# Rescheduling the history-digit preparation (`scale_raw` on ScalarE, `mask_digits` on VectorE) within a tile, and reordering the VectorE prologue around `mapq`

A Trainium2 kernel in raw Bass, reviewed for correctness before it was run.

## The reference

~~~python
import numpy as np
import jax
import jax.numpy as jnp
def _softmax(x, axis=-1):
    return jax.nn.softmax(x, axis=axis)
def _gelu(x):
    return jax.nn.gelu(x, approximate=True)
def _silu(x):
    return jax.nn.silu(x)
def _sigmoid(x):
    return jax.nn.sigmoid(x)
def _layernorm(x, axis=-1, eps=1e-05):
    m = jnp.mean(x, axis=axis, keepdims=True)
    v = jnp.var(x, axis=axis, keepdims=True)
    return (x - m) / jnp.sqrt(v + eps)
def _scatter_add(tgt, idx, src, axis=0):
    return tgt.at[idx].add(src)
def _segment_sum(src, seg, n):
    return jax.ops.segment_sum(src, seg, n)
kernel_name = 'mk_rec_standalone_d1_rec_r8_b88c2e'
def setup_inputs(seed: int=0):
    np.random.seed(seed)
    _w = jnp.asarray
    def _rec_inputs():
        import jax
        import jax.numpy as jnp
        _rk = jax.random.key(seed)
        r_user = jax.random.randint(jax.random.fold_in(_rk, 1), (2048, 1), 16, 49993, jnp.int32)
        r_item = jnp.stack([jax.random.randint(jax.random.fold_in(jax.random.fold_in(_rk, 2), 0), (2048,), 1, 1000, jnp.int32), jax.random.randint(jax.random.fold_in(jax.random.fold_in(_rk, 2), 1), (2048,), 1, 1000, jnp.int32), jax.random.randint(jax.random.fold_in(jax.random.fold_in(_rk, 2), 2), (2048,), 0, 1000, jnp.int32)], axis=1)
        r_rec_his = jax.random.randint(jax.random.fold_in(_rk, 3), (2048, 200, 3), 0, 1000, jnp.int32)
        return (r_user, r_item, r_rec_his)
    r_user, r_item, r_rec_his = _rec_inputs()
    def _L0_rec_setup():
        import jax, jax.numpy as jnp
        import numpy as np
        B, L = (256, 200)
        D_FEAT = 32
        E = 3 * D_FEAT
        U = 64
        HID_ATT = 36
        H1, H2 = (200, 80)
        V_USER, V_ITEM = (6250, 1000)
        EPS = 1e-08
        def _dice(x, alpha, gamma, beta):
            mean = jnp.mean(x, axis=0, keepdims=True)
            var = jnp.var(x, axis=0, ddof=1, keepdims=True)
            xn = (x - mean) / jnp.sqrt(var + EPS) * gamma + beta
            p = jax.nn.sigmoid(xn)
            return alpha * (1.0 - p) * xn + p * xn
        key = jax.random.key(seed)
        ks = jax.random.split(key, 24)
        f = jax.random.normal
        inp = {'user': jax.random.randint(ks[0], (B, 1), 0, V_USER), 'item': jax.random.randint(ks[1], (B, 3), 0, V_ITEM), 'rec_his': jax.random.randint(ks[2], (B, L, 3), 0, V_ITEM), 'table_user': f(ks[3], (V_USER, U), dtype=jnp.float32) * 0.05, 'table_i1': f(ks[4], (V_ITEM, D_FEAT), dtype=jnp.float32) * 0.05, 'table_i2': f(ks[5], (V_ITEM, D_FEAT), dtype=jnp.float32) * 0.05, 'table_i3': f(ks[6], (V_ITEM, D_FEAT), dtype=jnp.float32) * 0.05, 'w_att1': f(ks[7], (HID_ATT, 4 * E), dtype=jnp.float32) * 0.05, 'b_att1': jnp.zeros((HID_ATT,), jnp.float32), 'w_att2': f(ks[8], (1, HID_ATT), dtype=jnp.float32) * 0.05, 'b_att2': jnp.zeros((1,), jnp.float32), 'w1': f(ks[9], (H1, 2 * E + U), dtype=jnp.float32) * 0.05, 'b1': jnp.zeros((H1,), jnp.float32), 'a1': f(ks[10], (H1,), dtype=jnp.float32) * 0.05, 'g1': jnp.ones((H1,), jnp.float32), 'be1': jnp.zeros((H1,), jnp.float32), 'w2': f(ks[11], (H2, H1), dtype=jnp.float32) * 0.05, 'b2': jnp.zeros((H2,), jnp.float32), 'a2': f(ks[12], (H2,), dtype=jnp.float32) * 0.05, 'g2': jnp.ones((H2,), jnp.float32), 'be2': jnp.zeros((H2,), jnp.float32), 'w3': f(ks[13], (1, H2), dtype=jnp.float32) * 0.05, 'b3': jnp.zeros((1,), jnp.float32)}
        return inp
    _L0_rec_all = _L0_rec_setup()
    _L0_rec_in = {k: v for k, v in _L0_rec_all.items() if k in ('table_user', 'table_i1', 'table_i2', 'table_i3', 'w_att1', 'b_att1', 'w_att2', 'b_att2', 'w1', 'b1', 'a1', 'g1', 'be1', 'w2', 'b2', 'a2', 'g2', 'be2', 'w3', 'b3')}
    del _L0_rec_all
    return {'r_user': r_user, 'r_item': r_item, 'r_rec_his': r_rec_his, 'L0_rec_table_user': _L0_rec_in['table_user'], 'L0_rec_table_i1': _L0_rec_in['table_i1'], 'L0_rec_table_i2': _L0_rec_in['table_i2'], 'L0_rec_table_i3': _L0_rec_in['table_i3'], 'L0_rec_w_att1': _L0_rec_in['w_att1'], 'L0_rec_b_att1': _L0_rec_in['b_att1'], 'L0_rec_w_att2': _L0_rec_in['w_att2'], 'L0_rec_b_att2': _L0_rec_in['b_att2'], 'L0_rec_w1': _L0_rec_in['w1'], 'L0_rec_b1': _L0_rec_in['b1'], 'L0_rec_a1': _L0_rec_in['a1'], 'L0_rec_g1': _L0_rec_in['g1'], 'L0_rec_be1': _L0_rec_in['be1'], 'L0_rec_w2': _L0_rec_in['w2'], 'L0_rec_b2': _L0_rec_in['b2'], 'L0_rec_a2': _L0_rec_in['a2'], 'L0_rec_g2': _L0_rec_in['g2'], 'L0_rec_be2': _L0_rec_in['be2'], 'L0_rec_w3': _L0_rec_in['w3'], 'L0_rec_b3': _L0_rec_in['b3']}
def reference(r_user, r_item, r_rec_his, L0_rec_table_user, L0_rec_table_i1, L0_rec_table_i2, L0_rec_table_i3, L0_rec_w_att1, L0_rec_b_att1, L0_rec_w_att2, L0_rec_b_att2, L0_rec_w1, L0_rec_b1, L0_rec_a1, L0_rec_g1, L0_rec_be1, L0_rec_w2, L0_rec_b2, L0_rec_a2, L0_rec_g2, L0_rec_be2, L0_rec_w3, L0_rec_b3):
    import jax
    import jax.numpy as jnp
    def _L0_rec_ref(user, item, rec_his, table_user, table_i1, table_i2, table_i3, w_att1, b_att1, w_att2, b_att2, w1, b1, a1, g1, be1, w2, b2, a2, g2, be2, w3, b3):
        import jax, jax.numpy as jnp
        import numpy as np
        B, L = (256, 200)
        D_FEAT = 32
        E = 3 * D_FEAT
        U = 64
        HID_ATT = 36
        H1, H2 = (200, 80)
        V_USER, V_ITEM = (6250, 1000)
        EPS = 1e-08
        def _dice(x, alpha, gamma, beta):
            mean = jnp.mean(x, axis=0, keepdims=True)
            var = jnp.var(x, axis=0, ddof=1, keepdims=True)
            xn = (x - mean) / jnp.sqrt(var + EPS) * gamma + beta
            p = jax.nn.sigmoid(xn)
            return alpha * (1.0 - p) * xn + p * xn
        user_emb = table_user[user[:, 0]]
        item_emb = jnp.concatenate([table_i1[item[:, 0]], table_i2[item[:, 1]], table_i3[item[:, 2]]], axis=1)
        ub = jnp.concatenate([table_i1[rec_his[:, :, 0]], table_i2[rec_his[:, :, 1]], table_i3[rec_his[:, :, 2]]], axis=2)
        mask = rec_his[:, :, 0] == 0
        q = jnp.broadcast_to(item_emb[:, None, :], ub.shape)
        att_in = jnp.concatenate([q, ub, q - ub, q * ub], axis=-1)
        h = att_in @ w_att1.T + b_att1
        score = (h @ w_att2.T + b_att2)[..., 0]
        score = jnp.where(mask, 0.0, score)
        browse = jnp.einsum('bl,ble->be', score, ub)
        feat = jnp.concatenate([item_emb, browse, user_emb], axis=-1)
        x = _dice(feat @ w1.T + b1, a1, g1, be1)
        x = _dice(x @ w2.T + b2, a2, g2, be2)
        x = jax.nn.sigmoid(x @ w3.T + b3)
        return x[:, 0]
    y = _L0_rec_ref(r_user, r_item, r_rec_his, L0_rec_table_user, L0_rec_table_i1, L0_rec_table_i2, L0_rec_table_i3, L0_rec_w_att1, L0_rec_b_att1, L0_rec_w_att2, L0_rec_b_att2, L0_rec_w1, L0_rec_b1, L0_rec_a1, L0_rec_g1, L0_rec_be1, L0_rec_w2, L0_rec_b2, L0_rec_a2, L0_rec_g2, L0_rec_be2, L0_rec_w3, L0_rec_b3)
    return y
_drawn_inputs = setup_inputs
def setup_inputs(seed=0):
    import zlib
    import numpy as np
    out = dict(_drawn_inputs(seed))
    spreads = {'L0_rec_b_att1': (0.0, 0.322),
     'L0_rec_b1': (0.0, 0.8),
     'L0_rec_g1': (1.0, 0.2),
     'L0_rec_be1': (0.0, 0.751),
     'L0_rec_b2': (0.0, 0.8),
     'L0_rec_g2': (1.0, 0.6),
     'L0_rec_be2': (0.0, 0.787)}
    factors = {'L0_rec_a1': 7.103, 'L0_rec_a2': 8.0}
    for name, (base, spread) in spreads.items():
        noise = np.random.default_rng([zlib.crc32(name.encode()), seed]).standard_normal(out[name].shape)
        drawn = base * np.exp(spread * noise) if base else spread * noise
        out[name] = jnp.asarray(drawn.astype(out[name].dtype))
    for name, factor in factors.items():
        out[name] = (out[name] * factor).astype(out[name].dtype)
    return out
~~~

## The kernel before

This version passed the check below.

Parts that the change does not touch are left out, as marked.

~~~python
from contextlib import ExitStack
import concourse.bass as bass
from concourse import mybir
F32 = mybir.dt.float32
BF16 = mybir.dt.bfloat16
FP16 = mybir.dt.float16
I32 = mybir.dt.int32
U32 = mybir.dt.uint32
ALU = mybir.AluOpType
ACT = mybir.ActivationFunctionType
AX = mybir.AxisListType
FEAT = (1, 2, 0)
def build(nc, r_user, r_item, r_his, table_user, table_i1, table_i2, table_i3, w_att1, b_att1,
          w_att2, b_att2, w1, b1, a1, g1, be1, w2, b2, a2, g2, be2, w3, b3, out):
    B, HIST, NF = r_his.shape
    V, D = table_i1.shape
    VU, DU = table_user.shape
    HID = w_att1.shape[0]
    H1, H2 = w1.shape[0], w2.shape[0]
    tables = (table_i1, table_i2, table_i3)
    E = NF * D
    EPS = 1e-8
    ROUND = 1.5 * 2.0 ** 23
    POS = HIST // 2
    POSP = 112
    HI, LO = 40, 25
    MID = LO // 2
    FAR = 2.0 ** 100
    HB = 8
    LP = LO + 1
    HJ, U, W = HB + NF * HI, NF * LP, NF * LO
    TILE, HALF = 128, 64
    TILES = B // TILE
    STEPS = 16
    SLOTS = 32
    PER = 16
    RING = 6
    CHUNK = 16
    CHUNKS = TILE // CHUNK
    HELD = 4
    MH = H1 // 2
    ROUNDS = ((0, 4), (4, 8), (8, 12), (12, 16), (16, 19), (19, 22), (22, 25))
    NR = len(ROUNDS)
    assert HI * LO == V and HJ <= 128 and STEPS * 8 == TILE and 2 * POS == HIST
    with ExitStack() as ctx:
        def sb(name, shape, dt=F32):
            return ctx.enter_context(nc.sbuf_tensor(name, shape, dt))
        def pb(name, shape, dt=F32):
            return ctx.enter_context(nc.psum_tensor(name, shape, dt))
        def sem(name):
            return ctx.enter_context(nc.semaphore(name))
# ... lines 52 to 119 left out
        x1_rows = nc.dram_tensor("x1_rows", [MH, 2, B], F32).ap()
# ... lines 121 to 212 left out
        FIN = ["finish", "layer1"]
        PARTS = 7
        FIN_SLOT = 9
        EVERY = {0: "item", 1: "query", 2: ("digit", 1, 1), 3: ("digit", 0, 1), FIN_SLOT + PARTS - 1: "finish",
                 FIN_SLOT + PARTS: "layer1", 19: "userT", 20: ("digit", 1, 0), 21: ("digit", 0, 0)}
        IN_FIRST = {s: w for s, w in EVERY.items() if w not in FIN}
        IN_LAST = {s: w for s, w in EVERY.items() if w not in ("item", "query", ("digit", 1, 0), ("digit", 0, 0))}
# ... lines 220 to 223 left out
        def tasks_start(t):
            if isinstance(t, int) and t == 0:
                return len(prologue)
            return (t - 1) * len(EVERY) + (len(prologue) + len(IN_FIRST))
        def task_before(t, slot):
            return tasks_start(t) + sorted(tasks_of(t)).index(slot)
        LAST_FIN = tasks_start(TILES - 1) + len(IN_LAST)
# ... lines 231 to 234 left out
        SPLIT_DONE = 3 * NR
        LAG = 5
        AHEAD = 2
        N_SMALL = 2 * NF + 1 + 3 + 8
        EARLY = 3
# ... lines 240 to 243 left out
        def _(sp):
# ... lines 245 to 294 left out
            def keep_x1(t):
                await_ge(task_copied, task_before(t + 1, FIN_SLOT + PARTS) + 1)
                sp.dma_start(x1_rows[:, :, bass.ds(t * TILE, TILE)], x1_tile[:, :, :]).then_inc(x1_out, 16)
            def tile(t, odd, last=False):
                for n in range(STEPS):
                    if n >= 14 and not last:
# ... lines 301 to 322 left out
            with sp.Fori(0, TILES // 2 - 1) as pair:
                for odd in (1, 0):
                    tile(pair * 2 + (2 - odd), odd)
            tile(TILES - 1, 1, last=True)
            sp.wait_ge(head_copied, 8)
            sp.dma_start(out.rearrange("(o b) -> o b", o=1), probs).then_inc(out_done, 16)
            sp.wait_ge(out_done, 16)
        @block.gpsimd
        def _(pool):
# ... lines 332 to 344 left out
            def gather_items(features):
                for j in features:
                    pool.indirect_dma_start(out=item_rows[:, j, :], out_offset=None, in_=tables[FEAT[j]],
                                            in_offset=bass.IndirectOffsetOnAxis(ap=ids_now[:, j:j + 1], axis=0)
                                            ).then_inc(item_rows_in, 16)
            def gather_users(t, made):
                pool.tensor_copy(ids_now[:, NF:NF + 1], ids_u[:, bass.ds(t, 1), NF:NF + 1].rearrange("p o f -> p (o f)")
                                 ).then_inc(ids_ready, 1)
                await_ge(ids_ready, made)
                pool.indirect_dma_start(out=user_rows[:, :], out_offset=None, in_=table_user,
                                        in_offset=bass.IndirectOffsetOnAxis(ap=ids_now[:, NF:NF + 1], axis=0)
                                        ).then_inc(user_rows_in, 16)
            def split(t, n):
# ... lines 358 to 376 left out
                pool.tensor_tensor(parts[:, p2, :, 2, :], twice(score_r[:, :]), parts[:, p2, :, 1, :], ALU.subtract
                                   ).then_inc(parts_ready, 1)
            def step(t, n, last=False):
                split(t, n)
                if n == 1 and not last:
                    await_ge(task_full, task_before(t, 0) + 1)
                    copy_item_ids(t + 2, 2 * t + 3)
                    gather_items((0,))
                if n == 2 and not last:
                    gather_items((1, 2))
                if n == 3:
                    if not (isinstance(t, int) and t == 0):
                        await_ge(task_full, tasks_start(t) - 2)
                    gather_users(t, 2 * t + (3 if last else 4))
            chain(pool.memset(identf[:, :], 0.0))
            chain(pool.affine_select(out=identf[:, :], in_=identf[:, :], compare_op=ALU.not_equal, fill=1.0,
                                     base=0, pattern=[[-1, 128]], channel_multiplier=1))
            pool.tensor_copy(identb[:, :], identf[:, :]).then_inc(const_ready, 1)
            pool.tensor_copy(identh[:, :], identf[:, :]).then_inc(const_ready, 1)
            pool.tensor_scalar(minus_lo[:, :], identf[:, :], -float(LO), None, ALU.mult).then_inc(const_ready, 1)
            pool.tensor_scalar(minus_identb[:, :], identf[:, :], -1.0, None, ALU.mult).then_inc(const_ready, 1)
            chain(pool.iota(iota_i[:, :], pattern=[[1, HI]], base=1, channel_multiplier=0))
            chain(pool.tensor_copy(iota_hi[:, :], iota_i[:, :]))
            chain(pool.iota(iota_i[:, 0:LP], pattern=[[1, LP]], base=-LO, channel_multiplier=0))
            chain(pool.tensor_copy(iota_lo[:, :], iota_i[:, 0:LP]))
            column = far_column[:, :]
            chain(pool.tensor_scalar(column, iota_lo[0:1, 0:LO], float(LO - MID), None, ALU.add))
            chain(pool.tensor_tensor(far_rows[:, 0, :], column, column, ALU.mult))
            pool.tensor_scalar(far_rows[:, 0, :], far_rows[:, 0, :], -FAR, None, ALU.mult).then_inc(far_made, 1)
            pool.tensor_scalar(far_rows[:, 1, :], column, 2.0 * FAR, None, ALU.mult).then_inc(far_made, 1)
            chain(pool.memset(ids_u[:, TILES:TILES + 1, :].bitcast(F32), 0.0))
            pool.sem_inc(const_ready, 1)
            await_ge(item_ids_in, 16)
            for c in range(NF + 1):
                rows = V if c < NF else VU
                src = item_ids[:, :, FEAT[c]] if c < NF else user_ids[:, :]
                if c == NF:
                    copy_item_ids(0, 1)
                    gather_items((0, 1, 2))
                    await_ge(user_ids_in, 16)
                chain(pool.tensor_copy(ids_raw[:, :], src))
                chain(pool.tensor_scalar(ids_neg[:, :], ids_raw[:, :], 0.0, float(rows), ALU.is_lt, ALU.mult))
                chain(pool.tensor_tensor(ids_f[:, :], ids_raw[:, :], ids_neg[:, :], ALU.add))
                chain(pool.tensor_scalar(ids_u[:, 0:TILES, c], ids_f[:, :], 0.0, float(rows - 1), ALU.max, ALU.min))
# ... lines 421 to 428 left out
            for n in range(STEPS):
                step(TILES - 1, n, last=True)
        @block.tensor
        def _(pe):
# ... lines 433 to 471 left out
            def split_piece(r, piece, copied, odd, first=False):
                o = split_bank(first, r)
                l0, l1 = ROUNDS[r]
                if piece in (1, 2):
                    await_ge(split_copied, copied)
                    mm = pe.matmul(o, minus_identb[:, :], scores_b[:, odd, :, piece - 1, l0:l1], start=False,
                                   stop=(piece == 2), skip_group_check=True)
                else:
                    if piece != "rest" and not (isinstance(copied, int) and copied == 0):
                        await_ge(split_copied, copied)
                    mid = (l0 + l1) // 2
                    for lo in range(mid if piece == "rest" else l0, mid if piece == "first" else l1):
                        mm = pe.matmul(o[:, :, lo - l0], tableT[:, lo, :], queryT[:, :], start=(lo == l0), stop=False,
                                       skip_group_check=True)
                if piece != "first":
                    mm.then_inc(split_full, 1)
            def task(what, seq, t, part=0, parts_n=1):
                def share(items):
                    return items[part * len(items) // parts_n:(part + 1) * len(items) // parts_n]
                misc, misc_b = bank(seq)
                name = what if isinstance(what, str) else what[0]
                if isinstance(seq, int) and seq < len(prologue):
                    copied = {"query": ITEM0}.get(name, 0)
# ... lines 495 to 505 left out
                elif name == "tableT":
                    await_ge(tables_in, NF * 16)
                    for i in range(min(4, LO - 4 * what[1])):
                        lo = what[1] * 4 + i
                        mm = pe.transpose(misc[0:E, i * HJ:(i + 1) * HJ],
                                          table_blk[:, lo, :, :].rearrange("p j e -> p (j e)"), identf[0:HJ, 0:HJ])
                elif name == "w1T":
                    await_ge(small_in, 16 * N_SMALL)
                    for m in range(2):
                        for g in range(2):
                            i = g * 2 + m
                            mm = pe.transpose(misc[0:E, i * MH:(i + 1) * MH], w1_rows[:, m, g * E:(g + 1) * E],
                                              identf[0:MH, 0:MH])
                elif name == "w1uT":
                    for m in range(2):
                        mm = pe.transpose(misc[0:DU, m * MH:(m + 1) * MH], w1_rows[:, m, 2 * E:2 * E + DU],
                                          identf[0:MH, 0:MH])
                elif name == "w2T":
                    for m in range(2):
                        mm = pe.transpose(misc[0:MH, m * H2:(m + 1) * H2], w2_rows[:, m * MH:(m + 1) * MH],
                                          identf[0:H2, 0:H2])
                elif name == "digit":
                    hb, kind = what[2], what[1]
                    if kind == 1:
                        await_ge(digits_b_ready, t * 2 + hb + 1)
                    else:
                        await_ge(digit_hi_ready, t * 2 + hb + 1)
                    high, whole, masked = (x[:, :].rearrange("p (l f) -> p f l", f=NF) for x in (digit_hi, raw_h, digits_b))
                    for j in range(NF):
                        c = slice(2 * j * HALF, (2 * j + 2) * HALF)
                        if kind == 1:
                            mm = pe.transpose(misc_b[0:POS, c], masked[:, FEAT[j], :], identb[:, :])
                        else:
                            pe.matmul(misc[0:POS, c], whole[:, FEAT[j], :], identh[:, :], start=True, stop=False)
                            mm = pe.matmul(misc[0:POS, c], high[:, FEAT[j], :], minus_lo[:, :], start=False, stop=True)
                elif name == "item":
                    await_ge(item_rows_in, (t + 1) * (NF * 16))
                    mm = pe.transpose(misc[0:E, 0:TILE], item_rows[:, :, :].rearrange("p j e -> p (j e)"),
                                      identf[:, :])
                elif name == "query":
                    if isinstance(t, int) and t == 0:
                        await_ge(mapq_ready, 1)
                    mm = pe.matmul(misc[0:E + 1, 0:TILE], mapq[:, :], item_now[:, :], start=True, stop=True)
                elif name == "finish":
                    if part == 0:
# ... lines 551 to 555 left out
                elif name == "userT":
                    await_ge(user_rows_in, (t + 1) * 16)
                    mm = pe.transpose(misc[0:DU, 0:TILE], user_rows[:, :], identf[:, :])
                elif name == "layer1":
                    items = item_prev[:, :]
                    if isinstance(t, int) and t >= TILES - 2:
                        items = item_last[:, :] if t == TILES - 2 else item_now[0:E, :]
                    for m in range(2):
                        o = misc[0:MH, m * TILE:(m + 1) * TILE]
# ... lines 565 to 567 left out
                if part == parts_n - 1:
                    mm.then_inc(task_full, 1)
            def slot(t, s, odd, last=False):
                read_scores(t, s)
                here = tasks_of(t)
                if FIN_SLOT <= s < FIN_SLOT + PARTS:
                    end = FIN_SLOT + PARTS - 1
                    if end in here:
                        task("finish", task_before(t, end), t - 1, s - FIN_SLOT, PARTS)
                elif s in here:
                    what = here[s]
# ... lines 579 to 581 left out
                    elif what == "layer1":
                        of = t - 1
                    task(what, task_before(t, s), of)
                if s >= LAG:
                    add_scores(t, s - LAG)
                elif not (isinstance(t, int) and t == 0):
                    add_scores(t - 1, s - LAG + SLOTS)
                if s in split_at and not last:
                    r, piece = split_at[s]
                    if r == 0 and piece == "first":
                        await_ge(task_copied, task_before(t, 1) + 1)
                    split_piece(r, piece, SPLIT_DONE * (t + 1) + (3 * r + (piece if piece in (1, 2) else 0)), 1 - odd)
            pe.wait_ge(const_ready, 3)
            for seq, what in enumerate(prologue):
                task(what, seq, 0)
            for stage in range(3):
                for r in range(NR):
# ... lines 599 to 602 left out
                    if stage == 1 and r == 0:
                        pe.wait_ge(const_ready, 4)
                    split_piece(r, stage if stage else "all", NR * (stage - 1) + r + 1 if stage else 0, 0, first=True)
            pe.wait_ge(split_copied, 3 * NR)
            for t in range(TILES):
                for s in range(SLOTS):
                    slot(t, s, t % 2, last=t == TILES - 1)
            for s in range(SLOTS - LAG, SLOTS):
                add_scores(TILES - 1, s)
# ... lines 612 to 625 left out
        def _(act):
# ... lines 627 to 659 left out
            def task(what, seq, t):
                misc, misc_b = bank(seq)
                act.wait_ge(task_full, seq + 1)
                name = what if isinstance(what, str) else what[0]
                if name == "attw":
                    act.activation(vcol[:, :], misc[0:E, 0:2], ACT.Copy).then_inc(vcol_ready, 1)
                    act.activation(mapq[0:E, E:E + 1], misc[0:E, 0:1], ACT.Copy)
                    ins = act.activation(mapq[E:E + 1, :], misc[E:E + 1, 2:E + 3], ACT.Copy)
                elif name == "tableT":
                    i = what[1]
# ... lines 670 to 678 left out
                elif name == "digit":
                    kind, hb = what[1], what[2]
                    if not (isinstance(t, int) and t == 0):
                        if kind == 1:
                            act.wait_ge(hi_ready, (t - 1) * STEPS + 8 * hb + 8)
                        else:
                            act.wait_ge(lo_ready, (t - 1) * STEPS + 8 * hb + 8)
                    src = (misc_b if kind == 1 else misc)[0:POS, 0:2 * NF * HALF]
                    ins = act.activation(digits[:, hb, kind, :, :, :].rearrange("p g j d -> p j g d"),
                                         src.rearrange("p (j g) -> p j g", j=NF).unsqueeze(3)
# ... lines 689 to 703 left out
                elif name == "layer1":
# ... lines 705 to 708 left out
                    for m in range(2):
                        o = x1[:, m, t * TILE:(t + 1) * TILE] if direct else x1_tile[:, m, :]
                        ins = act.activation(o, misc[0:MH, m * TILE:(m + 1) * TILE], ACT.Identity, bias=par1[:, 0, m:m + 1])
                ins.then_inc(task_copied, 1)
            def collect_sums(t, w, j):
                k = 4 * t + w
                if j == 0:
# ... lines 716 to 718 left out
                    if w == 0 and not (isinstance(t, int) and t == 0):
                        act.wait_ge(task_full, task_before(t, FIN_SLOT + PARTS - 1) + 1)
                r = slice(hi_first(j) if j else 0, hi_first(j) + HI)
                act.dma_start(weightsum[r, w, :, :].rearrange("p l b -> p (l b)"),
                              wsum_ring[r, w % 2, j * LO:(j + 1) * LO, :].rearrange("p l b -> p (l b)")
                              ).then_inc(weightsum_in, 16)
            def scale_raw(h, taken):
                act.wait_ge(raw_in, 16 * (h + 1))
                act.activation(raw_f[:, :], raw[:, :], ACT.Identity, bias=offset[:, :], scale=1.0 / LO
# ... lines 728 to 732 left out
                act.activation(raw_f[:, :], raw_f[:, :], ACT.Identity, bias=round_up[:, :]).then_inc(raw_f_ready, 1)
                if not (isinstance(h, int) and h == 0):
                    act.wait_ge(digits_b_ready, h)
                act.wait_ge(raw_f_ready, 2 * h + 2)
                act.activation(digit_hi[:, :], raw_f[:, :], ACT.Identity, bias=round_down[:, :]).then_inc(digit_hi_ready, 1)
            def lo_rows(t, n):
                k = t * STEPS + n
                hb, g0 = n // 8, (n % 8) * PER
                if n in (0, 8):
                    if isinstance(t, int) and t == 0 and n == 0:
                        act.wait_ge(task_copied, DIGITS0)
                    elif n == 0:
                        act.wait_ge(task_copied, tasks_start(t))
                    else:
                        act.wait_ge(task_copied, task_before(t, 3) + 1)
                if ring_used(k, n):
                    act.wait_ge(wsum_full, sums_before(k, n))
                low = digits[:, hb, 0, g0:g0 + PER, :, 0]
                rows = onehot_hi[0:POS, ring_slot(n), :, 1:1 + 2 * NF].rearrange("p g (j i) -> p g j i", i=2)
                act.activation(rows[:, :, :, 0], low, ACT.Identity, bias=centre[:, :])
                act.activation(rows[:, :, :, 1], low, ACT.Square, bias=centre[:, :]).then_inc(lo_rows_ready, 1)
            def slot(t, s, odd, last=False):
                here = tasks_of(t)
                if s in here:
                    what = here[s]
                    of = t
                    if what in ("item", "query", ("digit", 1, 0), ("digit", 0, 0)):
                        of = t + 1
                    elif what in FIN:
                        of = t - 1
                    task(what, task_before(t, s), of)
                if s >= LAG:
                    copy_sums(t, s - LAG)
                elif not (isinstance(t, int) and t == 0):
                    copy_sums(t - 1, s - LAG + SLOTS)
                ahead = s // 2 + AHEAD
                if s % 2 == 0 and ahead < STEPS:
                    lo_rows(t, ahead)
                elif s % 2 == 0 and not last:
                    lo_rows(t + 1, ahead - STEPS)
                if s in (4, 5, 6) and not (isinstance(t, int) and t == 0):
                    collect_sums(t - 1, 3, s - 4)
                for w, first in enumerate((16, 20, 28)):
                    if first <= s < first + NF:
                        collect_sums(t, w, s - first)
                if s in (8, 23) and not last:
                    scale_raw(2 * t + 2 + s // 23, task_before(t, 21 if s == 23 else 3) + 1)
                if s == SLOTS - 2 and not last and not (isinstance(t, int) and t == 0):
                    act.wait_ge(x1_out, 16 * t)
                if s in split_at and split_at[s][1] != "first" and not last:
                    r, piece = split_at[s]
                    stage = piece if piece in (1, 2) else 0
                    if r == 0 and stage == 0 and not (isinstance(t, int) and t == 0):
                        for q in range(HELD):
                            act.wait_ge(scoretab_in[q], t * ((CHUNKS // HELD) * (NF * 16)))
                    split_copy(r, stage, SPLIT_DONE * (t + 1) + (3 * r + stage + 1), 1 - odd)
            act.wait_ge(bias_ready, 4)
            scale_raw(0, 0)
            act.wait_ge(blk_zero, 2)
            for seq, what in enumerate(prologue[:QUERY0]):
                task(what, seq, 0)
            act.wait_ge(small_in, 16 * N_SMALL)
            for seq in range(QUERY0, len(prologue)):
                task(prologue[seq], seq, 0)
            for n in range(AHEAD):
                lo_rows(0, n)
            scale_raw(1, DIGITS0)
            for stage in range(3):
                for r in range(NR):
                    split_copy(r, stage, NR * stage + r + 1, 0, first=True)
            for s in range(SLOTS):
                slot(0, s, 0)
            with act.Fori(0, TILES // 2 - 1) as pair:
                for odd in (1, 0):
                    for s in range(SLOTS):
                        slot(pair * 2 + (2 - odd), s, odd)
            for s in range(SLOTS):
                slot(TILES - 1, s, 1, last=True)
            for s in range(SLOTS - LAG, SLOTS):
                copy_sums(TILES - 1, s)
            for j in range(NF):
                collect_sums(TILES - 1, 3, j)
            for i, what in enumerate(FIN):
                task(what, LAST_FIN + i, TILES - 1)
            act.wait_ge(dve_tail, 1)
            act.activation(dice[0:MH, 0:2, 1], dice[0:MH, 0:2, 0], ACT.Sqrt).then_inc(root_ready, 1)
            act.wait_ge(dve_tail, 2)
            for q in range(4):
                for m in range(2):
                    c = slice(q * 512, (q + 1) * 512)
                    act.activation(gate1[:, m, c], x1[:, m, c], ACT.Sigmoid, bias=dice[0:MH, m, 4:5],
                                   scale=dice[0:MH, m, 3:4])
# ... lines 825 to 843 left out
        def _(dve):
            def onehot_high(t, n):
                k = t * STEPS + n
                hb, g0 = n // 8, (n % 8) * PER
                if n == 0:
                    dve.wait_ge(task_copied, DIGITS0 - 1 if isinstance(t, int) and t == 0 else tasks_start(t) - 1)
                elif n == 8:
                    dve.wait_ge(task_copied, task_before(t, 2) + 1)
                if ring_used(k, n):
                    dve.wait_ge(wsum_full, sums_before(k, n))
# ... lines 854 to 859 left out
            def onehot_low(t, n):
                k = t * STEPS + n
                hb, g0 = n // 8, (n % 8) * PER
                if n == 0:
                    dve.wait_ge(task_copied, DIGITS0 if isinstance(t, int) and t == 0 else tasks_start(t))
                elif n == 8:
                    dve.wait_ge(task_copied, task_before(t, 3) + 1)
                if not (isinstance(k, int) and k < 2):
                    dve.wait_ge(scaled_ready, k - 1)
                dve.tensor_tensor(onehot_lo[:, n % 2, :, :, :].rearrange("p q j (v d) -> p (q j) v d", d=2),
                                  digits[:, hb, 0, g0:g0 + PER, :, :].rearrange("p g j d -> p (g j) d").unsqueeze(2)
                                  .to_broadcast([POS, PER * NF, LP // 2, 2]),
                                  iota_lo[:, :].rearrange("p (v d) -> p v d", d=2).unsqueeze(1)
                                  .to_broadcast([POS, PER * NF, LP // 2, 2]),
                                  ALU.is_equal).then_inc(lo_ready, 1)
            def pick(t, s):
                k = t * SLOTS + s
                n = s // 2
                g0 = (s % 2) * 8
                dve.wait_ge(sel_full, k + 1)
                dve.tensor_reduce(score_j[:, n % 2, g0:g0 + 8, :].rearrange("p (q c) j -> p q (c j)", q=2),
                                  sel[0:POS, 2 * (s % 2):2 * (s % 2) + 2, 0:4 * W].rearrange("p q (c v) -> p q c v", v=LO),
                                  AX.X, ALU.max).then_inc(score_ready, 1)
            def scale(t, n):
                k = t * STEPS + n
                dve.wait_ge(lo_ready, k + 1)
                dve.wait_ge(parts_ready, k + 1)
                if not (isinstance(k, int) and k < 2):
                    dve.wait_ge(wsum_full, 2 * k - 2)
                ins = dve.tensor_tensor(
                    scaled_lo[:, n % 2, :, :, :].rearrange("p q i (u d) -> p (q i) u d", d=2),
                    onehot_lo[:, n % 2, :, :, :].rearrange("p q j v -> p q (j v)").unsqueeze(2)
                    .to_broadcast([POS, PER, 3, U]).rearrange("p q i (u d) -> p q i u d", d=2),
                    parts[:, n % 2, :, :, :].rearrange("p q i d -> p (q i) d").unsqueeze(2)
                    .to_broadcast([POS, 3 * PER, U // 2, 2]), ALU.mult)
                ins.then_inc(scaled_ready, 1)
            def mask_digits(h, taken):
                dve.wait_ge(digit_hi_ready, h + 1)
                if not (isinstance(taken, int) and taken == 0):
                    dve.wait_ge(task_full, taken)
                first = raw[:, :].rearrange("p (l f) -> p l f", f=NF)[:, :, 0:1].to_broadcast([2 * HALF, POS, NF])
                dve.scalar_tensor_tensor(digits_b[:, :].rearrange("p (l f) -> p l f", f=NF), first, 1.0,
                                         digit_hi[:, :].rearrange("p (l f) -> p l f", f=NF), ALU.min, ALU.mult
                                         ).then_inc(digits_b_ready, 1)
            def step(t, n, last=False):
                pick(t, 2 * n)
                if n + AHEAD < STEPS:
                    onehot_high(t, n + AHEAD)
                elif not last:
                    onehot_high(t + 1, n + AHEAD - STEPS)
                onehot_low(t, n)
                pick(t, 2 * n + 1)
                if n == 6 and not last:
                    mask_digits(2 * t + 2, task_before(t, 2) + 1)
                if n == 13 and not last:
                    mask_digits(2 * t + 3, task_before(t, 20) + 1)
                if n > 0:
                    scale(t, n - 1)
                elif not (isinstance(t, int) and t == 0):
                    scale(t - 1, STEPS - 1)
            dve.memset(centre[:, :], float(LO - MID)).then_inc(bias_ready, 1)
            dve.memset(round_up[:, :], ROUND).then_inc(bias_ready, 1)
            dve.memset(round_down[:, :], 1.0 - ROUND).then_inc(bias_ready, 1)
            dve.memset(offset[:, :], -float(MID) / LO).then_inc(bias_ready, 1)
            dve.memset(w2col[:, :], 0.0).then_inc(dve_tail_pre, 1)
            dve.memset(wd[:, :], 0.0).then_inc(dve_tail_pre, 1)
            dve.wait_ge(dve_tail_pre, 2)
            dve.memset(w2col[:, E:E + 1], 1.0).then_inc(attw_ready, 1)
            dve.memset(table_blk[:, :, :, :], 0.0).then_inc(blk_zero, 1)
            dve.memset(far[:, :, :], 0.0).then_inc(far_zero, 1)
            dve.wait_ge(far_zero, 1)
            dve.memset(far_rows[:, 2, :], -FAR).then_inc(far_made, 1)
            dve.memset(tableT[E:E + 1, :, :], 0.0).then_inc(dve_tail_pre, 1)
            dve.memset(item_now[E:E + 1, :], 1.0)
            dve.wait_ge(dve_tail_pre, 3)
            dve.memset(tableT[E:E + 1, :, hi_first(NF - 1):HJ], 1.0).then_inc(blk_zero, 1)
            dve.wait_ge(weights_in, (NF + 3) * 16)
            flat = [wa[:, a, :, :].rearrange("p j e -> p (j e)") for a in range(4)]
            dve.tensor_tensor(wd[0:HID, 0:E], flat[1], flat[2], ALU.subtract).then_inc(attw_ready, 1)
            dve.tensor_tensor(flat[0], flat[0], flat[2], ALU.add).then_inc(attw_ready, 1)
            mask_digits(0, 0)
            dve.memset(onehot_hi[96:POSP, :, :, :], 0.0).then_inc(rim_zero, 1)
            dve.memset(hiT[:, :, PER * POSP:], 0.0).then_inc(dve_tail_pre, 1)
            dve.wait_ge(rim_zero, 1)
            dve.memset(onehot_hi[0:POS, :, :, 0:1], 1.0)
            dve.memset(onehot_hi[0:POS, :, :, HB - 1:HB], 0.0).then_inc(dve_tail_pre, 1)
            dve.wait_ge(vcol_ready, 1)
            dve.wait_ge(const_ready, 2)
            dve.tensor_scalar(mapq[0:E, 0:E], identf[0:E, 0:E], vcol[:, 1:2], None, ALU.mult).then_inc(mapq_ready, 1)
            half = (HELD // 2) * NF * CHUNK * 3 * LO
            for h in range(2):
                dve.memset(scoretab_flat[:, h * half:(h + 1) * half].bitcast(F32), 0.0).then_inc(scoretab_clear, 1)
            dve.wait_ge(far_in, 3 * NF * 16)
            dve.wait_ge(scoretab_clear, 2)
            for h in range(2):
                for q in (2 * h, 2 * h + 1):
                    for j in range(NF):
                        ins = dve.tensor_copy(scoretab[0:HB, q, j, :, 0, :],
                                              far[:, j, :].unsqueeze(1).to_broadcast([HB, CHUNK, LO]))
                ins.then_inc(scoretab_zero, 1)
            dve.wait_ge(const_ready, 5)
            for n in range(AHEAD):
                onehot_high(0, n)
            mask_digits(1, DIGITS0 - 1)
            for n in range(STEPS):
                step(0, n)
            with dve.Fori(1, TILES - 1) as t:
                for n in range(STEPS):
                    step(t, n)
            for n in range(STEPS):
                step(TILES - 1, n, last=True)
            scale(TILES - 1, STEPS - 1)
            dve.wait_ge(x1_in, 16)
            for m in range(2):
                for q in range(EARLY):
                    dve.bn_stats(stats[0:MH, m, q, :], x1[:, m, q * 512:(q + 1) * 512])
            tail_n = [5]
            def chain(ins):
                tail_n[0] += 1
                ins.then_inc(dve_tail_pre, 1)
                dve.wait_ge(dve_tail_pre, tail_n[0])
            def moments(x, rows, m0, m1, q0):
                for m in range(m0, m1):
                    for q in range(q0, 4):
                        ins = dve.bn_stats(stats[0:rows, m, q, :], x(m)[:, q * 512:(q + 1) * 512])
                chain(ins)
                for m in range(m0, m1):
                    ins = dve.bn_aggr(mv[0:rows, m, :], stats[0:rows, m, :, :].rearrange("p q s -> p (q s)"))
                chain(ins)
                dve.tensor_scalar(dice[0:rows, m0:m1, 0], mv[0:rows, m0:m1, 1], float(B) / (B - 1), EPS,
                                  ALU.mult, ALU.add).then_inc(dve_tail, 1)
            def affine(rows, m0, m1, gamma, beta, alpha):
                d = dice[0:rows, m0:m1, :]
                dve.tensor_scalar(d[:, :, 5], alpha, -1.0, 1.0, ALU.mult, ALU.add)
                chain(dve.reciprocal(d[:, :, 2], d[:, :, 1]))
                chain(dve.tensor_tensor(d[:, :, 3], d[:, :, 2], gamma, ALU.mult))
                chain(dve.tensor_tensor(d[:, :, 6], mv[0:rows, m0:m1, 0], d[:, :, 3], ALU.mult))
                dve.tensor_tensor(d[:, :, 4], beta, d[:, :, 6], ALU.subtract).then_inc(dve_tail, 1)
            dve.wait_ge(task_copied, LAST_FIN + len(FIN))
# ... lines 999 to 1001 left out
            for q in range(4):
                for m in range(2):
                    c = slice(q * 512, (q + 1) * 512)
                    dve.wait_ge(gate_ready, 2 * q + m + 1)
                    chain(dve.tensor_scalar(gate1[:, m, c], gate1[:, m, c], dice[0:MH, m, 5:6], par1[:, 1, m:m + 1],
                                            ALU.mult, ALU.add))
                    dve.tensor_tensor(norm1[:, m, c], norm1[:, m, c], gate1[:, m, c], ALU.mult).then_inc(y_ready, 1)
            dve.wait_ge(head_copied, 4)
            moments(lambda m: x2, H2, 2, 3, 0)
            dve.wait_ge(root_ready, 2)
            affine(H2, 2, 3, par2[:, 2:3], par2[:, 3:4], par2[:, 1:2])
            for q in range(4):
                c = slice(q * 512, (q + 1) * 512)
                dve.wait_ge(gate_ready, 8 + q + 1)
                chain(dve.tensor_scalar(gate2[:, c], gate2[:, c], dice[0:H2, 2, 5:6], par2[:, 1:2], ALU.mult, ALU.add))
                dve.tensor_tensor(norm2[:, c], norm2[:, c], gate2[:, c], ALU.mult).then_inc(y_ready, 1)
_INS = ['r_user', 'r_item', 'r_rec_his', 'L0_rec_table_user', 'L0_rec_table_i1', 'L0_rec_table_i2',
        'L0_rec_table_i3', 'L0_rec_w_att1', 'L0_rec_b_att1', 'L0_rec_w_att2', 'L0_rec_b_att2', 'L0_rec_w1',
        'L0_rec_b1', 'L0_rec_a1', 'L0_rec_g1', 'L0_rec_be1', 'L0_rec_w2', 'L0_rec_b2', 'L0_rec_a2',
        'L0_rec_g2', 'L0_rec_be2', 'L0_rec_w3', 'L0_rec_b3']
def kernel(**inputs):
# ... lines 1023 to 1027 left out
    for name in _INS:
        a = np.ascontiguousarray(inputs[name])
        arrays[f"in_{name}_dram"] = a
        args.append(nc.dram_tensor(f"in_{name}_dram", a.shape, mybir.dt.from_np(a.dtype), kind="ExternalInput").ap())
    rows = inputs["r_user"].shape[0]
    out = nc.dram_tensor("out_0_dram", (rows,), F32, kind="ExternalOutput").ap()
# ... lines 1034 to 1037 left out
~~~

## The change

Each tile prepares two halves of history ids for later use: ScalarE derives the high digit, VectorE masks it, and TensorE transposes the result in the digit slots. The change moves both preparation stages later in the tile, to ScalarE slots 12 and 28 and VectorE steps 8 and 15, so they sit closer to their consumers and away from busier slots. It also builds the diagonal of `mapq` before the `onehot_hi` and `hiT` clears, so the first query matmul can start sooner.

~~~diff
--- before.py
+++ after.py
@@ -774,10 +774,10 @@
                     collect_sums(t - 1, 3, s - 4)
                 for w, first in enumerate((16, 20, 28)):
                     if first <= s < first + NF:
                         collect_sums(t, w, s - first)
-                if s in (8, 23) and not last:
-                    scale_raw(2 * t + 2 + s // 23, task_before(t, 21 if s == 23 else 3) + 1)
+                if s in (12, 28) and not last:
+                    scale_raw(2 * t + 2 + s // 28, task_before(t, 21 if s == 28 else 3) + 1)
                 if s == SLOTS - 2 and not last and not (isinstance(t, int) and t == 0):
                     act.wait_ge(x1_out, 16 * t)
                 if s in split_at and split_at[s][1] != "first" and not last:
                     r, piece = split_at[s]
@@ -908,11 +908,11 @@
                 elif not last:
                     onehot_high(t + 1, n + AHEAD - STEPS)
                 onehot_low(t, n)
                 pick(t, 2 * n + 1)
-                if n == 6 and not last:
+                if n == 8 and not last:
                     mask_digits(2 * t + 2, task_before(t, 2) + 1)
-                if n == 13 and not last:
+                if n == 15 and not last:
                     mask_digits(2 * t + 3, task_before(t, 20) + 1)
                 if n > 0:
                     scale(t, n - 1)
                 elif not (isinstance(t, int) and t == 0):
@@ -937,16 +937,16 @@
             flat = [wa[:, a, :, :].rearrange("p j e -> p (j e)") for a in range(4)]
             dve.tensor_tensor(wd[0:HID, 0:E], flat[1], flat[2], ALU.subtract).then_inc(attw_ready, 1)
             dve.tensor_tensor(flat[0], flat[0], flat[2], ALU.add).then_inc(attw_ready, 1)
             mask_digits(0, 0)
+            dve.wait_ge(vcol_ready, 1)
+            dve.wait_ge(const_ready, 2)
+            dve.tensor_scalar(mapq[0:E, 0:E], identf[0:E, 0:E], vcol[:, 1:2], None, ALU.mult).then_inc(mapq_ready, 1)
             dve.memset(onehot_hi[96:POSP, :, :, :], 0.0).then_inc(rim_zero, 1)
             dve.memset(hiT[:, :, PER * POSP:], 0.0).then_inc(dve_tail_pre, 1)
             dve.wait_ge(rim_zero, 1)
             dve.memset(onehot_hi[0:POS, :, :, 0:1], 1.0)
             dve.memset(onehot_hi[0:POS, :, :, HB - 1:HB], 0.0).then_inc(dve_tail_pre, 1)
-            dve.wait_ge(vcol_ready, 1)
-            dve.wait_ge(const_ready, 2)
-            dve.tensor_scalar(mapq[0:E, 0:E], identf[0:E, 0:E], vcol[:, 1:2], None, ALU.mult).then_inc(mapq_ready, 1)
             half = (HELD // 2) * NF * CHUNK * 3 * LO
             for h in range(2):
                 dve.memset(scoretab_flat[:, h * half:(h + 1) * half].bitcast(F32), 0.0).then_inc(scoretab_clear, 1)
             dve.wait_ge(far_in, 3 * NF * 16)
~~~

## The check

The check is the build for the chip, then a run in the instruction-level simulator with its race detector on. The run must end, and the outputs must be finite and agree with the reference within bounds. The ways it can end:

A. it passes
B. a data race: two accesses to the same memory (SBUF, PSUM or DRAM) that nothing orders, a PSUM bank conflict among them
C. a semaphore race: a wait that different increments can meet, or an increment or clear that is not ordered with a wait and can change what the wait sees
D. deadlock or hang: instructions wait on each other for ever, whether the build finds the cycle, the simulator stops, or the run times out
E. NaN or inf turns up in an output or on the way
F. wrong values: finite, but they differ from the reference by more than the check allows
G. a read of memory that was never written or still holds another tile's data, or an access out of bounds
H. the build refuses the kernel: no space, an operand or instruction that the hardware rules do not allow, or a check of the builder such as low-precision accumulation
I. the chip stops the program with an error

## The review, before the run

**Half indices.** `2 * t + 2 + s // 28` gives 2t+2 at slot 12 and 2t+3 at slot 28. The `taken` choice follows (`21 if s == 28 else 3`). `mask_digits` keeps the same halves. Increments per tile are unchanged: two each on `digit_hi_ready` and `digits_b_ready`, four on `raw_f_ready`.

**Reuse of `digit_hi`, `raw_h`, `digits_b`.**
- `scale_raw(h)` waits `digits_b_ready >= h`, so the previous mask has finished reading `digit_hi`.
- It is also passed the `task_full` count of PE slot 3 or 21, the last reader of `raw_h` and `digit_hi`.
- `mask_digits` waits `digit_hi_ready >= h+1`, then PE slot 2 or 20, the last reader of `digits_b`.
- All of these are explicit waits that do not depend on position. Safe.

**First half, cycle check.**
- PE slot 20 needs `digits_b_ready >= 2t+3`, from VectorE step 8, after `pick(16)` and `pick(17)`. PE has issued read 17 before slot 20.
- With `sel` double-buffered, read 20 needs `pick(18)`, which already follows the mask.
- The mask needs ScalarE slot 12. That needs `lo_rows(t, 8)` and `copy_sums(t, 7)`, hence PE slot 12 and VectorE about step 5. No cycle.

**Second half, cycle check.**
- VectorE step 15 masks after `pick(31)` and needs ScalarE slot 28.
- Slot 28 first runs `copy_sums(t, 23)`, `lo_rows(t+1, 0)` and `collect_sums(t, 2, 0)`. The six-deep ring asks for sums of step 10, added at PE slots 25 and 26. `tasks_start(t+1)` is reached at ScalarE slot 21.
- `scale_raw(2t+3)` also needs mask 2t+2 (step 8) and PE slot 21. None of these needs VectorE step 15.
- The consumers are PE slots 2 and 3 of tile t+1 (`digits_b_ready` and `digit_hi_ready >= 2t+4`), both later. The `x1_out` wait at slot 30 follows slot 28, so it cannot block it.

**Ends.** Tile 0 starts with two masks done (`mask_digits(0, 0)`, `mask_digits(1, DIGITS0 - 1)`), as PE slot 2 needs. The last tile skips both stages, so no half beyond 2·TILES−1 is requested.

**`mapq` move.**
- The multiply needs `vcol_ready`, from the ScalarE `attw` task. That relies on `attw_ready` and `blk_zero`, both incremented earlier in VectorE order.
- `const_ready >= 2` comes from Pool work that visibly needs no VectorE result.
- The clears pushed behind it touch `onehot_hi` and `hiT`, which no visible prologue task ahead of `attw` reads.
- ScalarE writes column E and row E of `mapq`; VectorE writes `[0:E, 0:E]`. These are disjoint, as before.
- The `dve_tail_pre` order (4 for `hiT`, 5 for column `HB - 1` of `onehot_hi`) is unchanged.

**Least trusted place: the sync queue's reload of `raw`, in omitted lines.** There is one `raw` buffer. Half 2t+3 may be loaded only after mask 2t+2, which moved from step 6 to step 8. The queue is in order and apparently also carries the `hiT` transposes and `scoretab` chunks.
- If it blocks on this mask before issuing the step-8 transpose or chunk 4, `pick(16)` and `pick(17)` never get data and the mask never runs.
- A reload placed after step 8's transpose only loses lead. If transposes run `AHEAD = 2` steps early, even sync step 7 is safe.
- Half 2t+2 should be loaded inside tile t, since a load of 2t+4 in the loop would run past the ids at tile TILES−2. By then every transpose of tile t−1 is issued, so waiting for step 15 is harmless.
- An implicit guard through `hi_ready` instead of `digits_b_ready` could turn this into a race. The explicit counter makes that less likely.

**Numerics and space.** No arithmetic, shape, dtype, allocation or PSUM use changes, so values, bounds and build rules should match the passing version.

Chances: A 65%, B 6%, C 2%, D 22%, E 1%, F 1%, G 1%, H 1%, I 1%.

Forecast: A

## The result

The version failed with a data race.

~~~text
RaceCondition: Single-core race (core 0)
WRITE(onehot_hi) without proper synchronization with prior op WRITE(onehot_hi) which is DVE instruction #18, but this WRITE is only synchronized with DVE instructions through #17.
Prior Instruction I-32140 : DVE Memset out=[dt.uint32@onehot_hi_set+589824:[[6144, 16], [1, 6144]]] mode=Const constant=0  update:S[rim_zero]++1
Current Instruction I-30565 : ACT Activation wait:S[task_copied]>=10 out=[dt.bfloat16@onehot_hi_set+1:[[12288, 100], [128, 16], [2, 3]]] in=[dt.bfloat16@digits_set:[[3072, 100], [2, 48]], dt.float32@centre_set:[[1, 100], [1, 1]], 1, 0] func=ActivationFunctionType.Identity 
~~~

## The repair

A later version passed the same check. Against the failing version:

~~~diff
--- before.py
+++ after.py
@@ -788,18 +788,19 @@
                     split_copy(r, stage, SPLIT_DONE * (t + 1) + (3 * r + stage + 1), 1 - odd)
             act.wait_ge(bias_ready, 4)
             scale_raw(0, 0)
             act.wait_ge(blk_zero, 2)
             for seq, what in enumerate(prologue[:QUERY0]):
                 task(what, seq, 0)
             act.wait_ge(small_in, 16 * N_SMALL)
             for seq in range(QUERY0, len(prologue)):
                 task(prologue[seq], seq, 0)
+            act.wait_ge(rim_zero, 1)
             for n in range(AHEAD):
                 lo_rows(0, n)
             scale_raw(1, DIGITS0)
             for stage in range(3):
                 for r in range(NR):
                     split_copy(r, stage, NR * stage + r + 1, 0, first=True)
             for s in range(SLOTS):
                 slot(0, s, 0)
             with act.Fori(0, TILES // 2 - 1) as pair:
~~~

## Why

**The fault.** The prologue move took the only ordering away from two writes to `onehot_hi`.

- VectorE clears the rim: `dve.memset(onehot_hi[96:POSP, :, :, :], 0.0).then_inc(rim_zero, 1)`. With `POSP = 112` this covers partitions 96 to 111, all columns.
- ScalarE fills the low-digit columns in `lo_rows`, through `onehot_hi[0:POS, ring_slot(n), :, 1:1 + 2 * NF]`. With `POS = HIST // 2`, the tool shows 100 partitions, 0 to 99.

The two overlap on partitions 96 to 99. The message matches: the memset starts at word 589824 = 96 × 6144, and the activation covers 100 partitions from column 1.

**How it was ordered before.** ScalarE did not wait on `rim_zero` before `lo_rows(0, 0)`: no ScalarE wait in view names it, and the tool found no such ordering. VectorE did, with `dve.wait_ge(rim_zero, 1)`, and only afterwards computed `mapq` and incremented `mapq_ready`. TensorE's first query matmul does `await_ge(mapq_ready, 1)` and then increments `task_full`. ScalarE's query task does `act.wait_ge(task_full, seq + 1)`, and ScalarE reaches `lo_rows(0, n)` only after the whole prologue. The `mapq` signal therefore also carried the news that the rim was clear.

**After the move.** The `mapq` multiply comes before the memset. Counting VectorE's prologue instructions from 1, leaving out waits:

- seven memsets through `w2col[:, E:E + 1]` are 1 to 7;
- `table_blk`, `far`, `far_rows`, `tableT`, `item_now` and the second `tableT` memset are 8 to 13;
- the two `tensor_tensor` are 14 and 15;
- `mask_digits(0, 0)` is 16;
- the `mapq` `tensor_scalar` is 17;
- the rim memset is 18.

This is the tool's "DVE instruction #18" with ScalarE "only synchronized with DVE instructions through #17". The same chain through `task_full` still works, but it now ends one instruction too early. The wait on the flagged activation, `task_copied>=10`, is the `DIGITS0` wait at `t = 0`, `n = 0`. It counts ScalarE's own copies and says nothing of the rim. The first digit task depends on `mask_digits(0, 0)`, which is earlier still.

**The repair.** The one added line, `act.wait_ge(rim_zero, 1)`, stands before `for n in range(AHEAD): lo_rows(0, n)`. It waits for the memset's own completion increment, so the overlapping writes are ordered whatever the timing. Every later `lo_rows` follows it in ScalarE's program. This is a cure and not a silencing of the check.

The wait cannot hang. The memset comes directly after the `mapq` multiply on VectorE with no wait between them, and ScalarE's query task, before the new wait, has already waited for that multiply through `task_full`. The line sits after the prologue tasks, so the early `mapq` stays early.

The other two `onehot_hi` memsets that the move also pushed back, on columns 0 and `HB - 1`, do not overlap columns 1 to 6 that `lo_rows` writes.

**Unrelated lines.** The move of `scale_raw` to slots 12 and 28 and of `mask_digits` to steps 8 and 15 has nothing to do with the fault. The repair leaves those lines and the `mapq` position alone, and that version passed.

**Not settled.** The message shows missing ordering. It does not show in which order the two writes would land on a chip.

## On a chip

It could do harm on a chip: if ScalarE's write came first, the memset would zero the low-digit columns of partitions 96 to 99 in a ring slot already filled for the first steps, so wrong finite scores for those history positions would be expected. The Trainium skill's overview page says the engines run in parallel and that unsynchronised access to the same memory is a real hazard; at the VectorE page's one cycle per memset element, the 6144 words per partition take about 6.4 µs. Whether ScalarE gets through the rest of its prologue inside that time is not shown.

## The review in hindsight

The step that went wrong is "The clears pushed behind it touch `onehot_hi` and `hiT`, which no visible prologue task ahead of `attw` reads." The sentence is true as it stands but does not make the move safe: it looked only for readers ahead of `attw`. The real question was who, downstream of `mapq_ready`, had relied on the clears being earlier, and writers count as much as readers.

The review did not ask what ordered the clears against later users on other engines. The code shown would have answered this. `lo_rows` writes `onehot_hi[0:POS, ...]`, the rim memset starts at partition 96, and `POS` is above 96. None of the ScalarE waits in view names `rim_zero`; the only visible chain from VectorE to `lo_rows(0, 0)` that covered the memset ran through `mapq_ready`, the query matmul and `task_full`.

The least-trusted place was given to the `raw` reload and most of the doubt to a deadlock. The repaired version keeps those new slots and steps and passed, so the check found no fault in that half of the change.

## What to carry to other kernels

When an instruction that increments a semaphore is moved earlier on its engine, list every instruction it has jumped over. For each one, look for an access on another engine or by a DMA that was ordered only through that semaphore, however many engines the chain passes through, and count write against write as well as write against read. Where such an access exists, give it a direct wait on the completion of the instruction it depends on, placed before the access, and check that the wait can be met there.
